# A change to a kernel

A Trainium2 kernel in raw Bass. Each change is traced through the code before it is run; then its result is given, and at the end why.

## The inputs

From the reference program:

~~~python
kernel_name = 'mk_prb_d2_jaxref_r8_4e878e'
~~~

The reference program's inputs, by name, type and shape:

~~~text
L0_attn_x: float32 [16, 512, 128]
L0_attn_W_DQ: float32 [64, 8]
L0_attn_W_UQ: float32 [8, 64]
L0_attn_W_DKV: float32 [128, 8]
L0_attn_W_UKV: float32 [16, 128]
L0_attn_W_QR: float32 [64, 8]
L0_attn_W_KR: float32 [64, 8]
L0_attn_W_O: float32 [8, 8]
L0_attn_q_norm_w: float32 [8]
L0_attn_k_norm_w: float32 [8]
L0_ffn_W_r: float32 [128, 128]
L0_ffn_W_k: float32 [128, 128]
L0_ffn_W_v: float32 [128, 128]
L0_ffn_mu_r: float32 [128]
L0_ffn_mu_k: float32 [128]
L1_attn_w_qkv: float32 [128, 384]
L1_attn_w_proj: float32 [128, 128]
L1_attn_b_proj: float32 [128]
L1_ffn_fc1_A: float32 [32, 128, 64]
L1_ffn_fc1_B: float32 [32, 64, 512]
L1_ffn_fc2_A: float32 [32, 512, 64]
L1_ffn_fc2_B: float32 [32, 64, 128]
L1_ffn_fc1_logits: float32 [32]
L1_ffn_fc2_logits: float32 [32]
~~~

## The kernel

This version passes the check below. Parts that the changes do not touch are left out, as marked.

~~~python
import collections
import math
from contextlib import ExitStack
from itertools import zip_longest
import numpy as np
import concourse.bass as bass
from concourse import mybir
F32 = mybir.dt.float32
BF16 = mybir.dt.bfloat16
I32 = mybir.dt.int32
U16 = mybir.dt.uint16
ALU = mybir.AluOpType
ACT = mybir.ActivationFunctionType
AX_X = mybir.AxisListType.X
P = 128
NB, T, D = 16, 512, 128
H, HD = 16, 8
NT = T // P
G = 4
NG = H // G
FF = 512
NF = FF // P
PRIM, RANK = 32, 64
NC = PRIM * RANK // P
VW = 32
SCALE = float(HD) ** -0.5
LN_EPS = 1e-5
RMS_EPS = 1.1920929e-07
NEG = -1e30
TWO_ONES = 1.0 + 0x3F80 / 2.0 ** 23
PHI = (1.0 + math.sqrt(5.0)) / 2.0
GELU_C, GELU_K = 0.7978845608028654, 0.044715
Q_PARTS = (0, 0, 1, 0, 1, 2)
K_PARTS = (0, 1, 0, 2, 1, 0)
TERMS = len(Q_PARTS)
BROW = 48
BIAS_ROWS = 4 * 3
MROW = BROW + BIAS_ROWS
KROWS = MROW + 2
E, HALF = 2, P // 2
STACK_DMAS = 2 * E * TERMS
MROW_DMAS = 2
FIRST, LAST = -2, NB
COMPOSE_FROM = 24
ST_BANKS, MAX_BANKS = 2, 4
PACKS = {
    0: (((0, 0),), ((2, 0), (2, 2)), ((0, 1),), ((1, 0), (3, 0)), ((0, 2),), ((1, 1), (3, 1)), ((0, 3),),
        ((2, 1), (2, 3)), ((1, 2), (3, 2)), ((1, 3), (3, 3))),
    1: tuple(((kt, j),) for kt in range(NT) for j in (1, 0, 3, 2)),
}
TILES = [[(p, pack, tile) for p, pack in enumerate(PACKS[layer]) for tile in pack] for layer in range(2)]
PACK_ROWS = len(PACKS[0])
EXPS = [len(PACKS[layer]) for layer in range(2)]
def beside_tiles(layer):
    seen, order = collections.Counter(), []
    for _, _, (kt, j) in TILES[layer]:
        e, qt = 1 - j % E, NT - 1 - kt
        order.append((e + E * seen[e, qt], qt))
        seen[e, qt] += 1
    return order
BESIDE = [beside_tiles(layer) for layer in range(2)]
def max_blocks(i):
    _, pack, tile = TILES[0][i]
    qt = BESIDE[0][i][1]
    if qt == 1:
        column, diagonal = 2 * P * pack.index(tile), (P, 3 * P)
    elif qt == NT - 1:
        column, diagonal = 0, (3 * P,)
    else:
        column, diagonal = (0 if qt == 2 else 3 * P), (2 * P, 3 * P)
    return column, (diagonal if tile == pack[-1] else None)
def max_column(j, qt):
    return 2 * NT * (j % E) + NT * (j // E) + qt
def place(layer, kt, j):
    if layer == 1:
        return G * kt + j, 0, T
    width = T - P * kt
    row, column = {0: (j, 0), 1: (G + j, 0), 3: (G + j, T - P), 2: (2 * G + j % 2, 2 * P * (j // 2))}[kt]
    return row, column, width
WORK_USES = {
    0: {"OT0": (1, 0, -1), "MT0": (4, 0, 0), "FR": (6, 1, 1), "FK": (8, 0, 1), "FV": (13, 0, 1),
# ... lines 82 to 89 left out
OTHER_WORK = {
    0: {"MIX": (0, 1), "LN": (4, 2), "NORM": (7, 2), "VALUES": (15, 1), "POST": (21, -1), "STORE": (22, -1),
        "SQUARE": (32, 2), "MEAN": (34, 2), "ROOT": (38, 2), "SCALE_QK": (43, 2)},
    1: {"LN": (4, 2), "NORM": (16, 2), "BESIDE": (22, -1), "STORE": (32, -1)},
}
USES = [sorted(((n, use[2]) for n, use in WORK_USES[layer].items()), key=lambda n: WORK_USES[layer][n[0]][0])
        for layer in range(2)]
def bf16_parts(x):
    parts, left = [], np.asarray(x, np.float64)
    for _ in range(3):
        bits = left.astype(np.float32).view(np.uint32)
        bits = ((bits + 0x7FFF + ((bits >> 16) & 1)) >> 16).astype(np.uint32)
        parts.append(bits.astype(np.uint16))
        left = left - (bits << 16).view(np.float32).astype(np.float64)
    return parts
def position_tables():
# ... lines 106 to 111 left out
    def sign_bits(x):
        return np.where(x > 0, 0x3F80, np.where(x < 0, 0xBF80, 0)).astype(np.uint16)
    q_rows, k_rows = np.zeros((BIAS_ROWS, T), np.uint16), np.zeros((BIAS_ROWS, T), np.uint16)
    for n, (query, key) in enumerate(((p, f1), (g * p, f2))):
        q_rows[3 * n:3 * n + 3], k_rows[3 * n:3 * n + 3] = bf16_parts(query), sign_bits(key)
    for n, (query, key) in enumerate(((g * g, -f1 * p), (g, -f2 * p)), start=2):
        q_rows[3 * n:3 * n + 3], k_rows[3 * n:3 * n + 3] = sign_bits(query), bf16_parts(key)
    near = np.exp(-np.abs(pos[:, None] - pos[None, :])) + np.float32(1e-8)
    near = near.astype(np.float64) / np.exp((f1 + f2 * g)[None, :] * (p[:, None] - p[None, :]) * SCALE)
    near = np.stack([near[P * b:P * b + P, P * b:P * b + P].T for b in range(NT)], axis=1)
    return order, q_rows, k_rows, near.astype(np.float32)
class Body:
    def __init__(self, layer, number, i=None):
        self.layer, self.number, self.i = layer, number, i
        self.beside = None
    def has(self, off):
        return 0 <= self.number + off < NB
    def parity(self, off):
        return (self.number + off) % 2
    def due(self, name, slot):
        at = {**WORK_USES[self.layer], **OTHER_WORK[self.layer]}[name]
        return at[0] == slot and self.has(at[-1])
    def out(self, name, slot, more=0):
        at, later, off = WORK_USES[self.layer][name]
        return at + later + more == slot and self.has(off)
    def after(self, name, slot, later):
        at, off = OTHER_WORK[self.layer][name]
        return at + later == slot and self.has(off)
    def count(self, per, extra=0, off=0):
        fixed = per * (self.number + off) + extra
        return fixed if self.i is None else self.i * (2 * per) + fixed
    def packs(self, layer, u, number, off=0):
        return EXPS[layer] * (NG * (self.number + off) + u) + number
    def use(self, name):
        table = USES[self.layer]
        before = sum(1 for n in range(FIRST, self.number) for _, off in table if 0 <= n + off < NB)
        for n, off in table:
            if n == name:
                break
            before += self.has(off)
        return before if self.i is None else self.i * (2 * len(table)) + before
    def other_layers_uses(self, name):
        other = self.beside
        slot = WORK_USES[self.layer][name][0] + (other.layer == 0)
        table = USES[other.layer]
        before = sum(1 for n in range(FIRST, other.number) for _, off in table if 0 <= n + off < NB)
        return before + sum(1 for n, off in table if WORK_USES[other.layer][n][0] < slot and other.has(off))
def run(body):
    for _ in body:
        pass
def run_first_layer(eng, body):
    for n in range(FIRST + 2, LAST - 1):
        run(body(Body(0, n)))
def run_both_layers(body, n):
    old, new = Body(0, LAST - 1 + n), Body(1, FIRST + n)
    old.beside, new.beside = new, old
    for _ in zip_longest(body(old), body(new)):
        pass
def run_second_layer(eng, body):
    for n in range(FIRST + 2, LAST + 1):
        run(body(Body(1, n)))
def wait(eng, sem, value):
    if not isinstance(value, int) or value > 0:
        eng.wait_ge(sem, value)
def wait_apart(eng, sem, value, passed):
    if not isinstance(value, int):
        eng.wait_ge(sem, value)
        eng.sem_inc(passed, 1)
    elif value > 0:
        eng.wait_ge(sem, value)
def build(nc, a, out):
    x_in = a["L0_attn_x"]
    x1_dram = nc.dram_tensor("x1_between_layers", (NB, T, D), F32).ap()
    parts_dram = nc.dram_tensor("parts_scratch", (2, 3, P, T), BF16).ap()
# ... lines 186 to 193 left out
    with ExitStack() as ctx:
        def sb(name, shape, dt=F32):
            return ctx.enter_context(nc.sbuf_tensor(name, shape, dt))
        def sem(name):
            return ctx.enter_context(nc.semaphore(name))
        s1 = ctx.enter_context(nc.psum_tensor("scores_for_max", [P, MAX_BANKS, T], F32))
        st = ctx.enter_context(nc.psum_tensor("scores_transposed", [P, ST_BANKS, T], F32))
        acc = ctx.enter_context(nc.psum_tensor("pv_acc", [P, T], F32))
        work = ctx.enter_context(nc.psum_tensor("work", [P, T], F32))
        stacks = sb("stacks", [P, 2, 2, H // E * T], BF16)
        qs = [stacks[:, p, 0, :].rearrange("p (h n) -> p h n", h=H // E) for p in range(2)]
        ks = [stacks[:, p, 1, :].rearrange("p (h n) -> p h n", h=H // E) for p in range(2)]
        stage_a2 = sb("stage_a2", [P, NC * FF])
        probs = sb("probs", [P, 2 * PACK_ROWS, T])
# ... lines 208 to 230 left out
        maxs = sb("maxs", [P, 2, G * NT])
        msp = sb("msp", [P, 2, G * NT], BF16)
# ... lines 233 to 267 left out
        setup_pool = sem("setup_pool")
# ... lines 269 to 271 left out
        S = []
        for layer in range(2):
# ... lines 274 to 284 left out
        ENGINES = 5
        SETUP_LOADS, LATER_LOADS = 18, 10
        def border(eng, n):
            eng.drain().then_inc(ready, 1)
            eng.wait_ge(ready, ENGINES * n)
# ... lines 290 to 293 left out
        def load_for_compose(eng, n):
            stage, name = compose_loads[n]
            eng.dma_start(stage.rearrange("p (c n) -> p c n", c=NC),
                          a[name].rearrange("(c p) n -> p c n", p=P)).then_inc(compose_in[n], 16)
        @block.sync
        def _(sp):
# ... lines 300 to 321 left out
            def body(B):
                s, layer = S[B.layer], B.layer
                def load_stack(side):
                    wait_apart(sp, s["parts_stored"], B.count(32, 32, 1), passed)
                    wait_apart(sp, s["st_ready"], B.count(NG * EXPS[layer], 0), passed)
                    dst = (qs, ks)[side][B.parity(1)]
                    for t, part in enumerate((Q_PARTS, K_PARTS)[side]):
                        heads = parts_dram[side, part].rearrange("(h e d) n -> e d h n", e=E, d=HD)
                        for e in range(E):
                            row = HALF * e + HD * t
                            sp.dma_start(dst[row:row + HD, :, :], heads[e]).then_inc(s["stack_loaded"], 16)
                def load_x(off):
                    wait_apart(sp, s["xn_done"], B.count(NT, 0, off), passed)
                    sp.dma_start(x_tile[:], x_src[layer][B.count(1, off)].rearrange("(t p) f -> p t f", p=P)
                                 ).then_inc(s["x_loaded"], 16)
                for u in range(NG):
                    if u == 0 and B.number == FIRST:
                        load_x(2)
                    off = (u + 1) // NG
                    nu = (u + 1) % NG
                    if B.has(off):
                        wait_apart(sp, s["work_taken"], B.use(f"MT{u}") + 1, passed)
                        for part in range(2):
                            sp.dma_start(
                                qs[B.parity(off)][MROW + part::HALF, G // E * nu:G // E * nu + G // E, :]
                                .rearrange("e j (x n) -> e (j x) n", n=P),
                                mT[2 * NT * E * part:2 * NT * E * (part + 1), :]).then_inc(s["mrow_loaded"], 16)
                    if u == 0 and B.has(-1):
                        if layer == 0:
                            wait(sp, s["post"], B.count(2, 0, -1))
                        elif B.has(-2):
                            sp.wait_ge(s["work_taken"], Body(1, B.number - 1).use("PR") + 1)
                        sp.dma_start(x_res[:], x_src[layer][B.count(1, -1)].rearrange("(t p) f -> p t f", p=P)
                                     ).then_inc(s["res_loaded"], 16)
                    if u < 2 and B.has(1) and (layer == 1 or u == 0):
                        load_stack(u)
                        if layer == 0:
                            load_stack(1)
                    if u == 2 and B.has(3):
                        load_x(3)
                    if u == 3 and B.has(2):
                        wait_apart(sp, s["stack_loaded"], B.count(16 * STACK_DMAS, 0, 2), passed)
                        for side in range(2):
                            wait_apart(sp, s["part2_done"], B.count(2, side + 1, 2), passed)
                            sp.dma_start(parts_dram[side].rearrange("a f n -> f a n"), parts[:, side]
                                         ).then_inc(s["parts_stored"], 16)
                    yield
# ... lines 369 to 377 left out
            run(first)
            sp.wait_ge(setup_pool, 5)
            run(body(Body(0, FIRST + 1)))
            run_first_layer(sp, body)
# ... lines 382 to 401 left out
        def _(pe):
# ... lines 403 to 414 left out
            def compose_first(slot):
                c = (slot - COMPOSE_FROM) // 2
                if slot < COMPOSE_FROM or slot % 2 or c >= NC:
                    return
                if c == 0:
                    pe.wait_ge(setup_dve, 6)
                    pe.wait_ge(compose_in[1], 16)
                last = mm(st[:, 0, :], stage_a1[:, P * c:P * c + P], stage_b1[:, FF * c:FF * c + FF],
                          start=(c == 0), stop=(c == NC - 1))
                if c == NC - 1:
                    last.then_inc(setup_pe, 1)
            def compose_second(slot):
                f, c = slot // NC, slot % NC
                if slot == 0:
                    pe.wait_ge(setup_dve, 7)
                    pe.wait_ge(compose_in[2], 16)
                last = mm(st[:, 1, P * f:P * f + P], stage_a2[:, FF * c + P * f:FF * c + P * f + P],
                          stage_b2[:, P * c:P * c + P], start=(c == 0), stop=(c == NC - 1))
                if slot == NF * NC - 1:
                    last.then_inc(setup_pe, 1)
            def body(B):
                s, layer = S[B.layer], B.layer
                def claim(name):
                    wait(pe, s["work_taken"], B.use(name))
                    if B.beside:
                        wait(pe, S[B.beside.layer]["work_taken"], B.other_layers_uses(name))
                def taken_out(name):
                    pe.wait_ge(s["work_taken"], B.use(name) + 1)
                def pv(off, pu, kt):
# ... lines 444 to 447 left out
                    if kt == 0:
                        wait(pe, s["acc_taken"], B.count(NG, pu, off))
                        if pu == 0 and layer == 0:
                            pe.wait_ge(s["vals_done"], B.count(1, 1, off))
# ... lines 452 to 459 left out
                def scores_t(u, i):
# ... lines 461 to 463 left out
                    if (kt, j) == pack[0]:
                        wait(pe, s["exp_done"], B.packs(layer, u, number) - ST_BANKS + 1)
                    q0 = P * kt if layer == 0 else 0
                    column = place(layer, kt, j)[1]
# ... lines 468 to 471 left out
                    if (kt, j) == pack[-1]:
                        last.then_inc(s["st_ready"], 1)
                def scores_max(off, su, i):
                    if su == 0 and i == 0:
                        pe.wait_ge(s["stack_loaded"], B.count(16 * STACK_DMAS, 16 * STACK_DMAS, off))
# ... lines 477 to 480 left out
                    if tile == pack[0]:
                        wait(pe, s["red_done"], before - MAX_BANKS + 1)
                    j, qt = BESIDE[layer][i]
                    bank, column = s1[:, before % MAX_BANKS, :], 0
# ... lines 485 to 507 left out
                def other(slot):
# ... lines 509 to 517 left out
                    if B.due(f"MT{u}", slot):
                        claim(f"MT{u}")
                        pe.wait_ge(s["msplit"], B.count(2 * NG, 2 * mu_ + 2, mo))
                        tr(work[0:2 * G * NT, 0:P // 2].bitcast(BF16), msp[:].rearrange("p a b -> p (a b)"),
                           identb[:]).then_inc(full, 1)
# ... lines 523 to 625 left out
            run_both_layers(body, 0)
            pe.wait_ge(S[0]["red_done"], NG * EXPS[0] * NB)
            run_both_layers(body, 1)
            border(pe, 1)
# ... lines 630 to 632 left out
        def _(act):
# ... lines 634 to 640 left out
            def body(B):
                s, layer = S[B.layer], B.layer
                full, taken = s["work_full"], s["work_taken"]
                def filled(name):
                    act.wait_ge(full, B.use(name) + 1)
                def other(slot):
                    u = slot // 16
                    mo, mu_ = (u + 1) // NG, (u + 1) % NG
                    if B.out(f"MT{u}", slot):
                        filled(f"MT{u}")
                        wait(act, s["mrow_loaded"], B.count(NG * 16 * MROW_DMAS, 16 * MROW_DMAS * mu_, mo))
                        fn(mT[:], work[0:2 * G * NT, 0:P // 2].bitcast(BF16), ACT.Copy).then_inc(taken, 1)
                    if B.out("XT", slot):
# ... lines 654 to 660 left out
                    if layer == 0:
# ... lines 662 to 667 left out
                        for t in range(NT):
                            if B.out(f"PJ{t}", slot):
                                filled(f"PJ{t}")
                                if t == 0:
                                    wait(act, s["vals_done"], B.count(1, 0, 2))
                                fn(big[:, t, :], work[:], ACT.Copy).then_inc(taken, 1)
                        if B.due("VALUES", slot):
                            wait(act, s["pv_done"], B.count(NG * NT, 0))
                            fn(vals[:, B.parity(1), :, :, 0:HD],
                               big[:, :, 3 * P:4 * P].rearrange("p t (h d) -> p t h d", h=H), ACT.Copy
                               ).then_inc(s["vals_done"], 1)
                        if B.out("FT", slot):
                            filled("FT")
                            if B.has(-1):
                                act.wait_ge(s["post"], B.count(2, 2, -1))
                            fn(ffn[:, B.parity(1)].rearrange("p t d -> p (t d)"), work[:], ACT.Copy, scale=0.5
# ... lines 684 to 690 left out
                    else:
                        for f in range(NF):
                            if B.out(f"H{f}", slot):
                                filled(f"H{f}")
                                wait(act, s["hidden_done"], B.count(NF, f, 1))
                                fn(fd[:], work[:], ACT.Copy)
                                fn(fa[:], work[:], ACT.Square, scale=GELU_K ** 0.5).then_inc(taken, 1)
# ... lines 698 to 703 left out
                        if B.out("VP", slot):
                            filled("VP")
                            wait(act, s["pv_done"], B.count(NG * NT, 0))
                            fn(vals[:, B.parity(1), :, :, 0:HD].rearrange("p t h d -> p (t h) d"),
                               work[:].rearrange("p (x d) -> p x d", d=HD), ACT.Copy).then_inc(taken, 1)
                        if B.out("Y", slot):
                            filled("Y")
                            if B.has(-1):
                                act.wait_ge(s["beside_done"], B.count(2, 2, -1))
                            fn(ffn[:, B.parity(1)].rearrange("p t d -> p (t d)"), work[:], ACT.Copy
                               ).then_inc(taken, 1)
                def first_part(side):
                    filled(("QT", "KT")[side])
                    wait(act, s["parts_stored"], B.count(32, 0, 2))
                    fn(parts[:, side, 0, :], work[:], ACT.Copy).then_inc(s["part0_done"], 1)
                def second_part(side):
                    act.wait_ge(taken, B.use(("QT", "KT")[side]) + 1)
                    fn(parts[:, side, 1, :], rest[:, side], ACT.Copy).then_inc(s["part1_done"], 1)
                for u in range(NG):
                    for kt in range(NT):
                        for j in range(G):
                            number, pack, tile = TILES[layer][4 * kt + j]
                            if B.has(0) and tile == pack[-1]:
                                if layer == 0 and number == 0:
                                    wait(act, s["pv_done"], B.count(NG * NT, NT * (u - 1)))
                                if layer == 1 and j == 0:
                                    wait(act, s["pv_done"], B.count(NG * NT, NT * (u - 1) + kt + 1))
                                act.wait_ge(s["st_ready"], B.count(NG * EXPS[layer], EXPS[layer] * u + number + 1))
                                row = place(layer, *tile)[0] + (PACK_ROWS * (u % 2) if layer == 0 else 0)
                                fn(probs[:, row, :], st[:, B.packs(layer, u, number) % ST_BANKS, :], ACT.Exp, scale=SCALE
                                   ).then_inc(s["exp_done"], 1)
                            eo, eu = (-1, NG - 1) if u == 0 else (0, u - 1)
                            if j == 1 and kt == NT - 1 and B.has(eo):
                                act.wait_ge(s["pv_done"], B.count(NG * NT, NT * eu + NT, eo))
                                if B.has(-1 if u < 2 else 0):
                                    filled(f"OT{u}")
                                fn(accS[:], acc[:], ACT.Copy).then_inc(s["acc_taken"], 1)
                            other(16 * u + 4 * kt + j)
                            yield
            run(body(Body(0, FIRST)))
            act.wait_ge(setup_pool, 5)
            run(body(Body(0, FIRST + 1)))
            act.wait_ge(stage_free, 3)
# ... lines 747 to 755 left out
        def _(dve):
            v = nc.vector
            def weigh(l):
                dve.wait_ge(compose_in[3 * l], 16)
                rows = (stage_a1, stage_b2)[l].rearrange("p (c n) -> p c n", c=NC)
                v.tensor_tensor(rows, rows, lcol[:, l, :].unsqueeze(2).broadcast_to([P, NC, P]),
                                ALU.mult).then_inc(setup_dve, 1)
            def set_up():
                dve.wait_ge(setup_in, 16 * SETUP_LOADS)
# ... lines 765 to 773 left out
                for l in range(2):
                    last = v.reduce_max(lst[:, l, 0:1], lall[:, l, :], AX_X)
                last.then_inc(rep_chain, 1)
                dve.wait_ge(rep_chain, 1)
                for l in range(2):
                    last = v.tensor_scalar(lst[:, l, 1:2], lst[:, l, 0:1], -1.0, None, ALU.mult)
                last.then_inc(setup_dve, 1)
                dve.wait_ge(setup_act, 2)
# ... lines 782 to 785 left out
                for l in range(2):
                    for two, rows in enumerate((slice(0, 64), slice(64, P))):
                        own = lall[rows, l, :].rearrange("p (c two) -> p two c", two=2)[:, two, :]
                        last = v.tensor_scalar(lcol[rows, l, :], own, lst[rows, l, 3:4], None, ALU.mult)
                last.then_inc(rep_chain, 1)
                dve.wait_ge(rep_chain, 3)
                dve.wait_ge(setup_pe, 2)
                v.tensor_tensor(wcat[:], s1[:, 0, :].rearrange("p (a n) -> p a n", a=4),
                                blocks[:].unsqueeze(1).broadcast_to([P, 4, P]), ALU.mult)
                v.tensor_tensor(normw[:, 1, :], normw[:, 0, :], normw[:, 1, :], ALU.mult).then_inc(rep_chain, 1)
                dve.wait_ge(rep_chain, 4)
                other_map = wcat[:, 2, :].rearrange("p (h d) -> p h d", h=H)
                v.tensor_tensor(other_map, other_map, normw[:, 0, :].unsqueeze(1).broadcast_to([P, H, HD]), ALU.mult)
                v.memset(xnT[:, :, 0:1], 0.0).then_inc(setup_dve, 1)
                weigh(0)
            def before_second_body():
                weigh(1)
                dve.wait_ge(later_in, 16 * LATER_LOADS)
                v.tensor_scalar(mu[:, 2:4], mu[:, 0:2], -1.0, 1.0, ALU.mult, ALU.add).then_inc(rep_chain, 1)
                dve.wait_ge(rep_chain, 5)
            def after_second_body():
                dve.wait_ge(setup_pe, 3)
                v.tensor_copy(w1[:], st[:, 0, :]).then_inc(stage_free, 1)
                dve.wait_ge(setup_pe, 4)
                v.tensor_scalar(w2[:].rearrange("p f d -> p (f d)"), st[:, 1, :], 0.5, None, ALU.mult
                                ).then_inc(stage_free, 1)
                v.memset(vals[:, 1], 0.0).then_inc(rep_chain, 1)
                dve.wait_ge(rep_chain, 6)
                v.memset(vals[:, 1, :, :, HD:HD + 1].rearrange("p t h d -> p (t h) d"), 1.0
                         ).then_inc(stage_free, 1)
            def body(B):
                s, layer = S[B.layer], B.layer
                full, taken = s["work_full"], s["work_taken"]
                def filled(name):
                    dve.wait_ge(full, B.use(name) + 1)
                def taken_out(name):
                    dve.wait_ge(taken, B.use(name) + 1)
                def link(op, name, per, n, off):
                    op.then_inc(s[name], 1)
                    dve.wait_ge(s[name], B.count(per, n, off))
                def first(u, kt):
                    mo, mu_ = (u + 1) // NG, (u + 1) % NG
                    if kt == 0 and B.has(mo):
                        m = maxs[:, mu_ % 2, :]
                        dve.wait_ge(s["red_done"], B.packs(layer, mu_ + 1, 0, mo))
                        link(v.tensor_scalar(msp[:, 0, :], m, -1.0, None, ALU.mult),
                             "msplit", 2 * NG, 2 * mu_ + 1, mo)
                        v.scalar_tensor_tensor(out=msp[:, 1, :], in0=m, scalar=-1.0, in1=msp[:, 0, :],
                                               op0=ALU.mult, op1=ALU.subtract).then_inc(s["msplit"], 1)
                def other(slot):
                    u = slot // 16
                    oo, ou = (-1, u + 2) if u < 2 else (0, u - 2)
                    if B.out(f"OT{u}", slot):
                        filled(f"OT{u}")
                        heads = work[:].rearrange("p (t j c) -> p t j c", t=NT, j=G)
                        link(v.reciprocal(rsum[:], heads[:, :, :, HD]), "rec", NG, ou + 1, oo)
                        if ou == 0 and layer == 0 and B.has(oo - 1):
                            dve.wait_ge(s["post"], B.count(2, 2, oo - 1))
                        v.tensor_tensor(
                            att[:, :, G * HD * ou:G * HD * (ou + 1)].rearrange("p t (j d) -> p t j d", j=G),
                            heads[:, :, :, 0:HD], rsum[:].unsqueeze(3).broadcast_to([P, NT, G, HD]),
                            ALU.mult).then_inc(taken, 1)
                    if B.due("LN", slot):
                        dve.wait_ge(s["x_loaded"], B.count(16, 16, 2))
                        for t in range(NT):
                            last = v.bn_stats(stats[:, t, :], x_tile[:, t, :])
                        last.then_inc(s["ln"], 1)
                        wait_apart(dve, s["ln"], B.count(3, 1, 2), passed)
                        for t in range(NT):
                            last = v.bn_aggr(mv[:, t, :], stats[:, t, :])
                        link(last, "ln", 3, 2, 2)
                        v.tensor_scalar(mv[:, :, 1], mv[:, :, 1], LN_EPS, None, ALU.add).then_inc(s["ln"], 1)
                    if B.due("NORM", slot):
                        dve.wait_ge(s["pow_ln"], B.count(1, 1, 2))
                        for t in range(NT):
                            v.tensor_scalar(xn[:, t, :], x_tile[:, t, :], mv[:, t, 0:1], rstd[:, t:t + 1],
                                            ALU.subtract, ALU.mult).then_inc(s["xn_done"], 1)
                    for side, name in enumerate(("QT", "KT")):
                        if B.out(name, slot, 1):
                            leave_rest(side)
                    if layer == 0:
                        if B.due("MIX", slot):
                            xt = xnT[:, B.parity(1), :]
                            for n, mix in enumerate((fa, fb)):
                                link(v.tensor_scalar(mix[:], xt[:, 1:T + 1], mu[:, n:n + 1], None, ALU.mult),
                                     "mix_done", 4, 2 * n + 1, 1)
                                v.scalar_tensor_tensor(out=mix[:], in0=xt[:, 0:T], scalar=mu[:, 2 + n:3 + n],
                                                       in1=mix[:], op0=ALU.mult, op1=ALU.add
                                                       ).then_inc(s["mix_done"], 1)
                        if B.out("FV", slot):
                            filled("FV")
                            v.scalar_tensor_tensor(out=fa[:], in0=fc[:], scalar=1.0, in1=work[:],
                                                   op0=ALU.add, op1=ALU.mult).then_inc(taken, 1)
                        if B.due("MEAN", slot):
                            dve.wait_ge(s["sq_done"], B.count(1, 1, 2))
                            link(v.reduce_sum(ssq[:].rearrange("p (t x) -> p t x", t=NT),
                                              sqr[:].rearrange("p t (x d) -> p t x d", d=HD), AX_X),
                                 "rms", 4, 1, 2)
                            link(v.tensor_scalar(ssq[:], ssq[:], 1.0 / HD, RMS_EPS, ALU.mult, ALU.add),
                                 "rms", 4, 2, 2)
                            v.reciprocal(ssq[:], ssq[:]).then_inc(s["rms"], 1)
                        if B.due("SCALE_QK", slot):
                            dve.wait_ge(s["root_done"], B.count(1, 1, 2))
                            qk = big[:, :, 0:2 * P].rearrange("p t (x d) -> p t x d", d=HD)
                            v.tensor_tensor(qk, qk, rrms[:].rearrange("p (t x) -> p t x", t=NT)
                                            .unsqueeze(3).broadcast_to([P, NT, 2 * H, HD]), ALU.mult
                                            ).then_inc(s["rms"], 1)
                    else:
                        for f in range(NF):
                            if B.out(f"H{f}", slot, 1):
                                gelu_inner(f)
                            if B.out(f"H{f}", slot, 3):
                                gelu_outer(f)
                        if B.out("PR", slot):
                            filled("PR")
                            dve.wait_ge(s["beside_done"], B.count(2, 2, -1))
                            wait(dve, s["x_stored"], B.count(16 * NT, 0, -1))
                            v.tensor_tensor(x_new[:].rearrange("p t d -> p (t d)"), work[:],
                                            x_res[:].rearrange("p t d -> p (t d)"), ALU.add).then_inc(taken, 1)
                def leave_rest(side):
                    filled(("QT", "KT")[side])
                    dve.wait_ge(s["part0_done"], B.count(2, side + 1, 2))
                    v.tensor_tensor(rest[:, side], work[:], parts[:, side, 0, :], ALU.subtract).then_inc(taken, 1)
                def gelu_inner(f):
                    taken_out(f"H{f}")
                    v.scalar_tensor_tensor(out=fb[:], in0=fa[:], scalar=1.0, in1=fd[:], op0=ALU.add,
                                           op1=ALU.mult).then_inc(s["gelu"], 1)
                def gelu_outer(f):
                    dve.wait_ge(s["tanh_done"], B.count(NF, f + 1, 1))
                    v.scalar_tensor_tensor(out=big[:, f, :], in0=fc[:], scalar=1.0, in1=fd[:],
                                           op0=ALU.add, op1=ALU.mult).then_inc(s["hidden_done"], 1)
                for u in range(NG):
                    for kt in range(NT):
                        first(u, kt)
                        so, su = (0, u + 2) if u < 2 else (1, u - 2)
                        for j in range(NT):
                            m = NT * kt + j
                            number, pack, tile = TILES[layer][m]
                            if B.has(so) and layer == 0 and tile == pack[-1]:
                                dve.wait_ge(s["s1_ready"], B.packs(0, su, number + 1, so))
                                bank = s1[:, B.packs(0, su, number, so) % MAX_BANKS, :]
                                jh, qt = BESIDE[0][m]
                                column = max_column(jh, qt)
                                if qt == 1:
                                    v.reduce_max(maxs[:, su % 2, column - NT:column + 1:NT],
                                                 bank.rearrange("p (b n) -> p b n", b=2), AX_X
                                                 ).then_inc(s["red_done"], 1)
                                elif qt == 0:
                                    wide = max_column(jh, 2)
                                    v.reduce_max(maxs[:, su % 2, wide:wide + 1], bank[:, 0:3 * P], AX_X)
                                    v.reduce_max(maxs[:, su % 2, column:column + 1], bank[:, 3 * P:T], AX_X
                                                 ).then_inc(s["red_done"], 1)
                                else:
                                    v.reduce_max(maxs[:, su % 2, column:column + 1], bank, AX_X
                                                 ).then_inc(s["red_done"], 1)
                            if B.has(so) and layer == 1 and j % 2 == 1:
                                dve.wait_ge(s["s1_ready"], B.packs(1, su, m + 1, so))
                                column = max_column(*BESIDE[1][m - 1])
                                bank = (B.packs(1, su, m, so) - 1) % MAX_BANKS
                                v.reduce_max(maxs[:, su % 2, :].rearrange("p (e x) -> p e x", e=E)[:, :, column],
                                             s1[:, bank:bank + 2, :], AX_X).then_inc(s["red_done"], 2)
                            other(16 * u + 4 * kt + j)
                            yield
            for slot, _ in enumerate(body(Body(0, FIRST))):
                if slot == OTHER_WORK[0]["NORM"][0]:
                    set_up()
            before_second_body()
            run(body(Body(0, FIRST + 1)))
            after_second_body()
            run_first_layer(dve, body)
            dve.wait_ge(S[0]["part2_done"], 2 * NB)
            run_both_layers(body, 0)
            dve.wait_ge(S[0]["work_taken"], Body(0, LAST).use("OT0"))
            run_both_layers(body, 1)
            border(dve, 1)
            run_second_layer(dve, body)
            border(dve, 2)
        @block.gpsimd
        def _(pool):
            g = nc.gpsimd
            g.memset(half[:], -0.5).then_inc(setup_pool, 1)
            pool.wait_ge(setup_pool, 1)
            g.memset(a_batch[:], T)
            def clear_first_buffers():
                g.memset(vals[:, 0], 0.0).then_inc(setup_pool, 1)
                g.memset(stacks[:, :, 0, :].bitcast(F32), 0.0).then_inc(setup_pool, 1)
                g.memset(stacks[:, :, 1, :].bitcast(F32), TWO_ONES).then_inc(setup_pool, 1)
                pool.wait_ge(setup_pool, 4)
                g.memset(vals[:, 0, :, :, HD:HD + 1].rearrange("p t h d -> p (t h) d"), 1.0).then_inc(setup_pool, 1)
                pool.wait_ge(setup_pool, 5)
            def body(B):
                s, layer = S[B.layer], B.layer
                def third_part(side):
                    pool.wait_ge(s["part1_done"], B.count(2, side + 1, 2))
                    g.tensor_tensor(parts[:, side, 2, :], rest[:, side], parts[:, side, 1, :],
                                    ALU.subtract).then_inc(s["part2_done"], 1)
                def store():
                    first = B.i is None and B.number == 1
                    if not first:
                        wait(pool, s["x_stored"], B.count(16 * NT, 0, -1))
                        g.tensor_tensor(slots_now[:, layer, :], slots_now[:, layer, :], a_batch[:], ALU.add
                                        ).then_inc(s["slots_moved"], 1)
                        wait_apart(pool, s["slots_moved"], B.count(1, 0, -1), passed)
                    if layer == 0:
                        pool.wait_ge(s["post"], B.count(2, 2, -1))
                    else:
                        pool.wait_ge(s["work_taken"], B.use("PR") + 1)
                    for t in range(NT):
                        g.indirect_dma_start(x_dst[layer],
                                             bass.IndirectOffsetOnAxis(slots_now[:, layer, t:t + 1], 0),
                                             x_new[:, t, :], None).then_inc(s["x_stored"], 16)
                def other(slot):
                    if B.due("STORE", slot):
                        store()
                    if B.after("LN", slot, 1):
                        pool.wait_ge(s["ln"], B.count(3, 3, 2))
                        g.tensor_tensor(rstd[:], mv[:, :, 1], half[:, 0:NT], ALU.pow).then_inc(s["pow_ln"], 1)
                    if layer == 0:
                        if B.out("FK", slot, 1):
                            pool.wait_ge(s["work_taken"], B.use("FK") + 1)
                            g.tensor_tensor(fd[:], fd[:], fd[:], ALU.mult).then_inc(s["kact_done"], 1)
                        if B.due("POST", slot):
                            pool.wait_ge(s["work_taken"], B.use("OT1") + 1)
                            pool.wait_ge(s["res_loaded"], B.count(16, 16, -1))
                            wait(pool, s["x_stored"], B.count(16 * NT, 0, -1))
                            g.tensor_tensor(x_new[:], x_res[:], att[:], ALU.add).then_inc(s["post"], 1)
                            pool.wait_ge(s["post"], B.count(2, 1, -1))
                            g.tensor_tensor(x_new[:], x_new[:], ffn[:, B.parity(-1)], ALU.add
                                            ).then_inc(s["post"], 1)
                        if B.after("SCALE_QK", slot, 1):
                            pool.wait_ge(s["rms"], B.count(4, 4, 2))
                            k = big[:, :, P:2 * P]
                            kh = k.rearrange("p t (h d) -> p t h d", h=H)
                            g.tensor_tensor(kh, kh, normw[:, 1, :].unsqueeze(1).unsqueeze(1)
                                            .broadcast_to([P, NT, H, HD]), ALU.mult).then_inc(s["k_done"], 1)
                            pool.wait_ge(s["k_done"], B.count(2, 1, 2))
                            g.tensor_tensor(k, k, big[:, :, 2 * P:3 * P], ALU.add).then_inc(s["k_done"], 1)
                    else:
                        if B.due("BESIDE", slot):
                            pool.wait_ge(s["res_loaded"], B.count(16, 16, -1))
                            g.tensor_tensor(x_res[:], x_res[:], ffn[:, B.parity(-1)], ALU.add
                                            ).then_inc(s["beside_done"], 1)
                            pool.wait_ge(s["beside_done"], B.count(2, 1, -1))
                            g.tensor_tensor(x_res[:], x_res[:], bproj[:].unsqueeze(1).broadcast_to([P, NT, D]),
                                            ALU.add).then_inc(s["beside_done"], 1)
                    for side, name in enumerate(("QT", "KT")):
                        if B.out(name, slot, 3):
                            third_part(side)
                def mask(off, u, kt):
                    exps = max(n for n, pack in enumerate(PACKS[0]) if (kt, G - 1) in pack) + 1
                    wait_apart(pool, s["exp_done"], B.count(NG * EXPS[0], EXPS[0] * u + exps, off), passed)
                    row, column, width = place(0, kt, 0)
                    row += PACK_ROWS * (u % 2)
                    if kt == 2:
                        diag = probs[:, row:row + G // 2, :].rearrange("p a (b n) -> p (a b) n", n=width)[:, :, 0:P]
                    else:
                        diag = probs[:, row:row + G, column:column + P]
                    g.affine_select(out=diag, in_=diag, compare_op=ALU.is_ge, fill=0.0, base=0,
                                    pattern=[[0, G], [1, P]], channel_multiplier=-1).then_inc(s["masked"], 1)
                for u in range(NG):
                    for kt in range(NT):
                        if layer == 0:
                            mo, mu_ = (-1, NG - 1) if u == 0 else (0, u - 1)
                            if kt < NT - 1 and B.has(mo):
                                mask(mo, mu_, kt + 1)
                            if kt == NT - 1 and B.has(0):
                                mask(0, u, 0)
                        if B.has(0) and layer == 1:
                            pool.wait_ge(s["exp_done"], B.count(64, 16 * u + 4 * kt + 4))
                            diag = probs[:, G * kt:G * kt + G, P * kt:P * kt + P]
                            g.tensor_tensor(diag, diag, near_bias[:, kt, :].unsqueeze(1).broadcast_to([P, G, P]),
                                            ALU.mult).then_inc(s["emul_pool"], 1)
                        for j in range(G):
                            other(16 * u + 4 * kt + j)
                            yield
            for slot, _ in enumerate(body(Body(0, FIRST))):
                if slot == OTHER_WORK[0]["NORM"][0]:
                    clear_first_buffers()
            run(body(Body(0, FIRST + 1)))
            pool.wait_ge(later_in, 16 * LATER_LOADS)
            run_first_layer(pool, body)
            run_both_layers(body, 0)
            run_both_layers(body, 1)
            border(pool, 1)
            run_second_layer(pool, body)
            border(pool, 2)
def kernel(**inputs):
    import numpy as _np
    import concourse.bacc as _bacc
    from concourse import mybir as _mybir
    from concourse.bass_utils import run_bass_kernel_spmd as _run
    f = {k: _np.asarray(v) for k, v in inputs.items()}
# ... lines 1078 to 1093 left out
    send["ident"] = _np.eye(P, dtype=_np.float32)
    send["causal"] = _np.where(n[None, :] > n[:, None], NEG, 0.0).astype(_np.float32)
    send["blocks"] = (n[None, :] // HD == n[:, None] // HD).astype(_np.float32)
    pos = _np.mod(_np.arange(T, dtype=_np.float32) * _np.float32((1.0 + _np.sqrt(5.0)) / 2.0), _np.float32(1.0))
    send["ebias"] = (_np.exp(-_np.abs(pos[:, None] - pos[None, :])) + _np.float32(1e-8)).astype(_np.float32)
    nc = _bacc.Bacc("TRN2", target_bir_lowering=False, num_devices=1)
    arrays, args = {}, {}
    for name, value in send.items():
        value = _np.ascontiguousarray(value)
        arrays[f"in_{name}_dram"] = value
        args[name] = nc.dram_tensor(f"in_{name}_dram", value.shape, _mybir.dt.from_np(value.dtype),
                                    kind="ExternalInput").ap()
    out = nc.dram_tensor("out_0_dram", (NB, T, D), _mybir.dt.float32, kind="ExternalOutput").ap()
# ... lines 1107 to 1110 left out
~~~

## The check

Each version is built for the chip and then run in the instruction-level simulator with its race detector on. The run must end, and the outputs must be finite and agree with the reference within bounds. A version can fail by a data race, a semaphore race, a deadlock, NaN or inf, wrong values, a read of memory that it has not written, or a refusal by the build. The simulator fills memory that was never written with NaN and refuses most reads of bytes that still belong to an earlier tile. The race detector takes semaphore waits and drains, with what follows from them, as order. Queue order serves between TensorE's matmuls and transposes, except in the row-tile case below; on another engine it does not order a compute instruction's write after an earlier compute instruction's read, whatever the distance. It also counts as data races, when nothing orders them, two engines on one PSUM bank and 32-partition quadrant, reads included; two matmuls from different row tiles of one tiling mode into one bank and quadrant; and two Pool instructions in which different Q7 cores both read or both write the same 16 partitions, the cores being counted from each operand's start partition. A wait on an engine's compute instruction covers its earlier compute instructions. Most reads of SBUF or PSUM bytes last written under another tensor's name are refused, padding included.

## Change 1, to the kernel above

~~~diff
--- before.py
+++ after.py
@@ -42,7 +42,7 @@
 MROW_DMAS = 2
 FIRST, LAST = -2, NB
 COMPOSE_FROM = 24
-ST_BANKS, MAX_BANKS = 2, 4
+ST_BANKS, MAX_BANKS = 3, 3
 PACKS = {
     0: (((0, 0),), ((2, 0), (2, 2)), ((0, 1),), ((1, 0), (3, 0)), ((0, 2),), ((1, 1), (3, 1)), ((0, 3),),
         ((2, 1), (2, 3)), ((1, 2), (3, 2)), ((1, 3), (3, 3))),
@@ -823,15 +823,6 @@
                 def link(op, name, per, n, off):
                     op.then_inc(s[name], 1)
                     dve.wait_ge(s[name], B.count(per, n, off))
-                def first(u, kt):
-                    mo, mu_ = (u + 1) // NG, (u + 1) % NG
-                    if kt == 0 and B.has(mo):
-                        m = maxs[:, mu_ % 2, :]
-                        dve.wait_ge(s["red_done"], B.packs(layer, mu_ + 1, 0, mo))
-                        link(v.tensor_scalar(msp[:, 0, :], m, -1.0, None, ALU.mult),
-                             "msplit", 2 * NG, 2 * mu_ + 1, mo)
-                        v.scalar_tensor_tensor(out=msp[:, 1, :], in0=m, scalar=-1.0, in1=msp[:, 0, :],
-                                               op0=ALU.mult, op1=ALU.subtract).then_inc(s["msplit"], 1)
                 def other(slot):
                     u = slot // 16
                     oo, ou = (-1, u + 2) if u < 2 else (0, u - 2)
@@ -916,11 +907,12 @@
                                            op0=ALU.add, op1=ALU.mult).then_inc(s["hidden_done"], 1)
                 for u in range(NG):
                     for kt in range(NT):
-                        first(u, kt)
                         so, su = (0, u + 2) if u < 2 else (1, u - 2)
                         for j in range(NT):
                             m = NT * kt + j
                             number, pack, tile = TILES[layer][m]
+                            if B.has(so) and m == 0:
+                                wait(dve, s["msplit"], B.count(2 * NG, 2 * (su - 1), so))
                             if B.has(so) and layer == 0 and tile == pack[-1]:
                                 dve.wait_ge(s["s1_ready"], B.packs(0, su, number + 1, so))
                                 bank = s1[:, B.packs(0, su, number, so) % MAX_BANKS, :]
@@ -938,12 +930,12 @@
                                 else:
                                     v.reduce_max(maxs[:, su % 2, column:column + 1], bank, AX_X
                                                  ).then_inc(s["red_done"], 1)
-                            if B.has(so) and layer == 1 and j % 2 == 1:
+                            if B.has(so) and layer == 1:
                                 dve.wait_ge(s["s1_ready"], B.packs(1, su, m + 1, so))
-                                column = max_column(*BESIDE[1][m - 1])
-                                bank = (B.packs(1, su, m, so) - 1) % MAX_BANKS
-                                v.reduce_max(maxs[:, su % 2, :].rearrange("p (e x) -> p e x", e=E)[:, :, column],
-                                             s1[:, bank:bank + 2, :], AX_X).then_inc(s["red_done"], 2)
+                                column = max_column(*BESIDE[1][m])
+                                v.reduce_max(maxs[:, su % 2, column:column + 1],
+                                             s1[:, B.packs(1, su, m, so) % MAX_BANKS, :], AX_X
+                                             ).then_inc(s["red_done"], 1)
                             other(16 * u + 4 * kt + j)
                             yield
             for slot, _ in enumerate(body(Body(0, FIRST))):
@@ -969,7 +961,7 @@
             def clear_first_buffers():
                 g.memset(vals[:, 0], 0.0).then_inc(setup_pool, 1)
                 g.memset(stacks[:, :, 0, :].bitcast(F32), 0.0).then_inc(setup_pool, 1)
-                g.memset(stacks[:, :, 1, :].bitcast(F32), TWO_ONES).then_inc(setup_pool, 1)
+                g.memset(stacks[:, :, 1, :].bitcast(F32), -TWO_ONES).then_inc(setup_pool, 1)
                 pool.wait_ge(setup_pool, 4)
                 g.memset(vals[:, 0, :, :, HD:HD + 1].rearrange("p t h d -> p (t h) d"), 1.0).then_inc(setup_pool, 1)
                 pool.wait_ge(setup_pool, 5)
@@ -1042,8 +1034,18 @@
                         diag = probs[:, row:row + G, column:column + P]
                     g.affine_select(out=diag, in_=diag, compare_op=ALU.is_ge, fill=0.0, base=0,
                                     pattern=[[0, G], [1, P]], channel_multiplier=-1).then_inc(s["masked"], 1)
+                def split_max(u):
+                    mo, mu_ = (u + 1) // NG, (u + 1) % NG
+                    if B.has(mo):
+                        m = maxs[:, mu_ % 2, :]
+                        pool.wait_ge(s["red_done"], B.packs(layer, mu_ + 1, 0, mo))
+                        g.tensor_copy(msp[:, 0, :], m).then_inc(s["msplit"], 1)
+                        pool.wait_ge(s["msplit"], B.count(2 * NG, 2 * mu_ + 1, mo))
+                        g.tensor_tensor(msp[:, 1, :], m, msp[:, 0, :], ALU.subtract).then_inc(s["msplit"], 1)
                 for u in range(NG):
                     for kt in range(NT):
+                        if kt == 0:
+                            split_max(u)
                         if layer == 0:
                             mo, mu_ = (-1, NG - 1) if u == 0 else (0, u - 1)
                             if kt < NT - 1 and B.has(mo):
~~~

### Trace

1. The hunks, in order.
 - Constants: `ST_BANKS, MAX_BANKS` go from 2, 4 to 3, 3. This touches `st`, `s1` and the `exp_done`/`red_done` reuse waits.
 - DVE `first` removed: it wrote `msp` from `maxs`, negated, and incremented `msplit`.
 - DVE loop: the `first` call goes, and a `msplit` wait is added at `m == 0`.
 - DVE layer 1: one reduction per tile, `red_done` +1, in place of one per pair with +2.
 - Pool `clear_first_buffers`: the memset of `stacks[:, :, 1, :]` viewed as F32 changes from `TWO_ONES` to `-TWO_ONES`.
 - Pool `split_max`: reads `maxs`, writes `msp` without negation, increments `msplit`, called at each `kt == 0`.

2. PSUM space. `s1` takes 3 banks, `st` 3, `acc` 1 and `work` 1: 8 banks of 2 KiB, exactly the 16 KiB of a partition. The old split was 4+2+1+1, also 8. Set-up's printed uses are `s1[:, 0, :]`, `st[:, 0, :]` and `st[:, 1, :]`, all still present. Part of `set_up` and of the PE set-up is left out, so other indices there are not judged.

3. Bank rotation. `scores_t` waits `exp_done >= p - 3 + 1`. For pack 0 and pack 1 the value is -2 and -1, for pack 2 it is 0, all skipped. Pack 3 reuses bank 0 and waits for 1, the exp of pack 0. Layer 0's last pack is 10*64-1 = 639, bank 0, and waits for 637 exps, so pack 636 (bank 0) is finished. ACT reads `% ST_BANKS` from the same constant. `scores_max` waits `red_done >= before - 2` and follows the same arithmetic. Part of both functions is left out, but these printed lines agree.

4. Layer 1 reductions. Does a +1 per tile match the PE's count? `EXPS[1]` is 16 and each pack holds one tile, so `number == m`. At m = 0, su = 0, batch 0, the wait is `s1_ready >= 1`, bank 0, then `red_done` = 1. At m = 7 the wait is 8, bank 1, and `red_done` becomes 8. At m = 15, bank 0, it becomes 16, which is what `split_max` waits for on unit 0: 16*(0+0+1). A two-bank slice would have run off the end with three banks (bank 2 with `bank + 2` = 4), but it is gone. The output is `[P, 1]` of `maxs` from a `[P, 512]` PSUM read, legal on VectorE. The old view selected columns `column` and `column + 8`. `BESIDE` alternates e, since `e = 1 - j % E` over j = 1, 0, 3, 2, so the two tiles of each pair name those two columns themselves. Every column is still written.

5. `maxs` reuse, now read by Pool and written by DVE. Is the write after the read? Unit su overwrites the buffer of unit su-2. The wait is `B.count(8, 2*(su-1), so)`. In batch 0, su = 2 asks for 2, both increments of unit 0. su = 3 asks for 4. For the next batch su = 0 asks for 8-2 = 6, units 0 to 2. su = 1 asks for 8. Each covers the old reader. At the very start the values are -2 and 0, with no earlier reader in that layer.

6. Change of layer. Layer 1's su = 0 and 1 in `Body(1, -1)` skip the wait. What orders them after Pool's layer 0 reads? DVE first waits on `S[0]["work_taken"]` up to `Body(0, LAST).use("OT0")`, which covers every layer 0 use counted before that one, MT3 of batch 15 included. ACT increments that count after `filled`, and the PE transpose waits `msplit >= 2*NG*15 + 8`. Both of Pool's reads are therefore finished.

7. `msp`. Pool overwrites it after `red_done` of unit mu_. DVE raised that after `s1_ready` from PE matmuls issued after the preceding MT transpose, and a wait on a PE instruction covers its earlier ones. The second split instruction reads `msp[:, 0, :]` after the `msplit` wait on the first. Operands are SBUF only, so the rule that GpSimd cannot touch PSUM is kept. `msplit` now has Pool as its only incrementer, and the PE's wait `2*mu_ + 2` still matches.

8. Can the new edges form a cycle? Pool at the start of u needs unit u+1 reduced, which DVE does during u-1. DVE at the start of u needs unit u's split, which Pool does at the start of u-1. Both point backwards in slots. No cycle shows in the printed code.

9. The sign change. `msp` held -m as two bf16 parts, and these reach `qs` rows `MROW` and `MROW + 1` of each half (60, 61, 124, 125) through `mT`. The matching `ks` rows carried ones, so the product added -m. Now `msp` holds +m: bf16(m) and m - bf16(m). The `ks` rows must hold -1.0 in every bf16 column.

10. What does `g.memset(stacks[:, :, 1, :].bitcast(F32), -TWO_ONES)` store? `TWO_ONES = 1.0 + 0x3F80 / 2.0 ** 23` has exponent bits of 1.0 and mantissa 0x3F80, so its word is 0x3F803F80: two bf16 values of +1.0. Negating a float flips only bit 31. The word becomes 0xBF803F80. The upper half is 0xBF80 = -1.0, while the lower half stays 0x3F80 = +1.0. Each bf16 pair along the row is therefore +1.0 at the even column and -1.0 at the odd column.

11. Is the row rewritten before use? `load_stack` writes `row:row + HD` with `row = HALF * e + HD * t`, t from 0 to 5: rows 0 to 47 and 64 to 111. The `mT` DMAs write only `qs`. The bias tables have `BIAS_ROWS` = 12 rows, 48 to 59 by the constants. No printed line writes `ks` rows 60 and 61 again. Some set-up loads are left out, but the memset's purpose is to fill exactly these rows.

12. Effect. The columns of `ks` are the keys of each head. An odd key's score becomes s - m as intended. An even key's becomes s + m. After `ACT.Exp` with `scale=SCALE`, even keys carry a factor exp(2*SCALE*m) relative to odd keys. The normalisation in `OT{u}` divides by the sum over all keys, so the factor does not cancel unless m is 0. With SCALE = 0.354 and m = 5 the factor is about 34. This holds in every batch and head of both layers.

13. Finite or not? Layer 0's q and k are RMS-normalised over 8 elements, so scores begin moderate. Overflow would need SCALE*(s+m) above about 88. The weights and inputs are not printed, so inf is possible but less likely than plain wrong numbers.

14. Weighing. The bank rotation, the `maxs` and `msp` orders and the counts all close. The fault in step 10 is arithmetic and certain on every schedule: half of each constant row has the wrong sign. Nothing in it disturbs ordering or space. The forecast is finite outputs that disagree with the reference, with overflow as the lesser alternative.

Verdict before the run: it gives wrong values (chance of passing: 3 in 100).

### Result

The version produced NaN or inf.

~~~text
NonfiniteError: dt.float32@scores_transposed_set:[[1536, 128], [1, 512]]_acted has 7 nonfinite elements, 0.01068115234375%
~~~

## Trying a fix

Steps 10 and 12 found it: even keys score s + m. The message's seven nonfinite elements sit in the `ACT.Exp` over one 512-column bank of `scores_transposed`, row step 1536 for three banks; step 13's overflow occurred. Both halves of the memset word must be 0xBF80.

~~~diff
--- before.py
+++ after.py
@@ -962,5 +962,5 @@
                 g.memset(vals[:, 0], 0.0).then_inc(setup_pool, 1)
                 g.memset(stacks[:, :, 0, :].bitcast(F32), 0.0).then_inc(setup_pool, 1)
-                g.memset(stacks[:, :, 1, :].bitcast(F32), -TWO_ONES).then_inc(setup_pool, 1)
+                g.memset(stacks[:, :, 1, :].bitcast(F32), -(1.0 + 0xBF80 / 2.0 ** 23)).then_inc(setup_pool, 1)
                 pool.wait_ge(setup_pool, 4)
                 g.memset(vals[:, 0, :, :, HD:HD + 1].rearrange("p t h d -> p (t h) d"), 1.0).then_inc(setup_pool, 1)
~~~

The value -(1.0 + 0xBF80 / 2.0 ** 23) is exact in fp32, with word 0xBF80BF80, so every key carries -1.0 and its score becomes s - m. Unused `ks` rows still meet zeros in `qs`. Counts, waits and space stay unchanged. The remaining risk is a fault the overflow hid: a race around `split_max` or the three-bank rotation, partly in left-out lines. The printed counts close, so a pass is likely. Chance of passing: 88 in 100.

The patched version passed the check.

The pass confirms that the constant word was the only fault the check could see. The patched version was not run on a chip. The patch cures the fault: both halves of each word now read -1.0, so every key again gets s - m. It adds no order and gives up no part of the change. The three-bank split and `split_max` passed together with it; no run tested either alone.

## Why change 1 failed

The rule that decides is float encoding, and it comes from the code: a sign on an fp32 value flips bit 31 alone, which is the sign of the upper packed bf16 only. Before the change, `TWO_ONES` needed no sign because `msp` was already negated. A chip would be harmed too: the packed word and the stabilising subtraction are wrong there as well.

The trace in hindsight. The cause was reached in steps 9 to 12; the wrong turn is step 13: "inf is possible but less likely than plain wrong numbers". It leaned on layer 0's RMS normalisation, although `k` receives a further addend there, and the printed `SQUARE`, `MEAN` and `ROOT` work is absent from layer 1. Step 12's m = 5 was an invented size. The subtraction of m is what keeps the exponent bounded, and half the keys had it reversed, over 16 batches, 16 heads and two layers. A few maxima of about 126 or more are enough, where an even key scores close to its maximum, since s + m then passes 251. The printed code shows that the guard is lost; it does not print the magnitudes, so neither overflow nor a finite wrong result could be excluded beforehand. Step 14 and the verdict repeat step 13's ranking.

Step 6 also misnames a transpose: unit 3 of batch 15 goes through `MT2` of `Body(0, 15)`, because `mu_ = (u + 1) % NG`. Its threshold, `2*NG*15 + 8`, is right for that one.

To carry over. When a sign moves into a constant that packs two bf16 values in one fp32 word, write out both halves, since negation reaches only the upper one. If that constant carries the softmax max subtraction, weigh exp overflow beside plain wrong values, and rank neither lower without the magnitudes.
